# A change to a kernel

A Trainium2 kernel in raw Bass. Each change is traced through the code before it is run; then its result is given, and at the end why.

## The inputs

From the reference program:

~~~python
kernel_name = 'mk_macaron_d2_jaxref_r8_a08d59'
~~~

The reference program's inputs, by name, type and shape:

~~~text
L0_attn_x: float32 [8, 256, 256]
L0_attn_W_in: float32 [1024, 256]
L0_attn_conv_w: float32 [512, 4]
L0_attn_conv_b: float32 [512]
L0_attn_Wx: float32 [160, 512]
L0_attn_dt_ln_w: float32 [128]
L0_attn_b_ln_w: float32 [16]
L0_attn_c_ln_w: float32 [16]
L0_attn_Wdt: float32 [512, 128]
L0_attn_dt_bias: float32 [512]
L0_attn_A: float32 [512, 16]
L0_attn_D: float32 [512]
L0_attn_Wout: float32 [256, 512]
L0_ffn_gate_w: float32 [16, 256]
L0_ffn_w13: float32 [16, 352, 256]
L0_ffn_w2: float32 [16, 256, 176]
L0_ffn_sw13: float32 [704, 256]
L0_ffn_sw2: float32 [256, 352]
L1_attn_Wq: float32 [256, 256]
L1_attn_bq: float32 [256]
L1_attn_Wk: float32 [256, 256]
L1_attn_bk: float32 [256]
L1_attn_Wv: float32 [256, 256]
L1_attn_bv: float32 [256]
L1_attn_Wo: float32 [256, 256]
L1_attn_bo: float32 [256]
L1_ffn_SU_ug: float32 [256]
L1_ffn_SU_dp: float32 [1024]
L1_ffn_Wscale_ug: float32 [2048]
L1_ffn_Wscale_dp: float32 [256]
L1_ffn_W_up: float32 [1024, 256]
L1_ffn_W_gate: float32 [1024, 256]
L1_ffn_W_down: float32 [256, 1024]
~~~

## The kernel

This version passes the check below. Parts that the changes do not touch are left out, as marked.

~~~python
from contextlib import ExitStack
import numpy as np
import concourse.bass as bass
from concourse import mybir
F32 = mybir.dt.float32
F32R = mybir.dt.float32r
ALU = mybir.AluOpType
ACT = mybir.ActivationFunctionType
AX_X = mybir.AxisListType.X
P = 128
BATCH, SEQ, HID = 8, 256, 256
TOK = BATCH * SEQ
# ... lines 13 to 15 left out
KB = HID // P
# ... lines 17 to 24 left out
IN, NST, KCONV, RANK = 512, 16, 4, 128
IB = IN // P
XP = RANK + 2 * NST
HEADS, HD = 16, 16
MASKED = -1e30
class Sem:
    def __init__(self, k, name, per=0, credit=0, passes=0, total=0):
        self.per, self.key = per, k.kind + name
        key = self.key
        if key in k.used:
            self.sem, self.base = k.used[key]
        else:
            self.sem, self.base = k.ctx.enter_context(k.nc.semaphore(key)), credit
            if credit:
                k.credits.append(self)
        k.used[key] = self.sem, self.base + (total or passes * per)
    def at(self, count, it=0):
        v = it * self.per + (count + self.base)
        assert not isinstance(v, int) or v > 0, (self.key, count, it)
        return v
class Kern:
    def __init__(self, nc, ctx):
        self.nc, self.ctx, self.kind, self.credits, self.used = nc, ctx, "", [], {}
        self.base = 20480
        self.psum = ctx.enter_context(nc.psum_tensor("psum", [P, 8, 512], F32))
        self.X = self.keep("X", [P, TILES, HID])
# ... lines 51 to 57 left out
        self.xst = self.keep("x_stage", [P, 2, 2, HID])
# ... lines 59 to 62 left out
        self.half = self.keep("minus_half", [P, 16])
# ... lines 64 to 74 left out
        self.s_half = Sem(self, "half")
# ... lines 76 to 79 left out
    def at(self, name, shape, dt, off):
        return self.nc.alloc_sbuf_tensor_at(name, list(shape), dt, offset=off)
    def keep(self, name, shape, dt=F32):
        t = self.at(name, shape, dt, self.base)
        self.base += -(-4 * int(np.prod(shape[1:])) // 32) * 32
        return t
class Arena:
    def __init__(self, k, tag):
        self.k, self.tag, self.off = k, tag, k.arena
    def new(self, name, shape, dt=F32, over=None):
        off = self.off if over is None else over
        t = self.k.at(self.tag + name, shape, dt, off)
        end = off + -(-4 * int(np.prod(shape[1:])) // 32) * 32
# ... lines 93 to 96 left out
    at = tile * P
# ... lines 98 to 114 left out
class Tail:
# ... lines 116 to 118 left out
        self.two = False
# ... lines 120 to 152 left out
        c, self.two = NCH - 1, True
# ... lines 154 to 170 left out
        self.two = False
    def bank(self, p=1):
# ... lines 173 to 242 left out
        for kb in range(KB):
# ... lines 244 to 271 left out
    def choose(self, e, c, bank, part=None):
# ... lines 273 to 311 left out
    def store_gates(self, e, table, chunks=range(NCH)):
        for c in chunks:
            cols = slice(c * CHUNK, (c + 1) * CHUNK)
# ... lines 315 to 318 left out
    def sync(self, e):
# ... lines 320 to 323 left out
        for p in range(2):
            e.wait_ge(self.s_add.sem, self.s_add.at(p + 1, NCH - 1))
            rows = slice((TILES - 4 + 2 * p) * P, (TILES - 2 + 2 * p) * P)
# ... lines 327 to 329 left out
    def pool(self, e, c, slot):
        if slot in (0, 2) and not self.last:
# ... lines 332 to 336 left out
            if c < self.by_act:
                e.tensor_tensor(k.rs[:, p, :], k.rs[:, p, :], k.half[:, 0:2], ALU.pow).then_inc(self.s_pw.sem, 1)
# ... lines 339 to 342 left out
            else:
                e.tensor_tensor(k.rs[:, p, :], k.rs[:, p, :], k.half[:, 0:2], ALU.pow).then_inc(self.s_rs.sem, 1)
# ... lines 345 to 398 left out
class Glu:
    WCOLS = 2 * KB * P + HID
# ... lines 401 to 412 left out
    def __init__(self, k, tag, sizes, pack, gates, before, tail, handed=False):
# ... lines 414 to 417 left out
        self.tiles, G = sum(sizes), max(sizes)
        self.G = G
        self.before, self.tail = before, tail
# ... lines 421 to 493 left out
    def first(self, e, tiles=None):
# ... lines 495 to 501 left out
    def piece(self, e, j):
# ... lines 503 to 506 left out
        at, cols = i % self.PIECES, slice(c * CHUNK, (c + 1) * CHUNK)
# ... lines 508 to 543 left out
    def gu(self, e, j):
# ... lines 545 to 552 left out
        cols = slice(c * CHUNK, (c + 1) * CHUNK)
        for half in range(2):
            for kb in range(KB):
                w = slice((half * KB + kb) * P, (half * KB + kb + 1) * P)
                m = three(e, k.psum[:, b + half, :], self.wH[slot][:, w], self.wL[slot][:, w],
                          k.xH[:, kb, cols], k.xL[:, kb, cols], kb == 0, kb == KB - 1)
            m.then_inc((self.s_gu if half else self.s_gs).sem, 1)
    def down(self, e, j):
# ... lines 561 to 564 left out
        w, slot, end = slice(2 * KB * P, 2 * KB * P + HID), self.tile(j) % self.G, t == self.sizes[g] - 1
        for n in range(4):
            rows = slice(n * P, (n + 1) * P)
            m = three(e, self.sums(n // 2)[:, (n % 2) * HID:(n % 2 + 1) * HID], self.hH[:, j % 2, rows],
# ... lines 569 to 754 left out
        t, ps = self.tail, self.k.psum
# ... lines 756 to 779 left out
        t, ps = self.tail, self.k.psum
# ... lines 781 to 833 left out
class Reentry(Entry):
# ... lines 835 to 837 left out
    def pe(self, e, j):
# ... lines 839 to 843 left out
        if self.LOGITS.get(j) == 0:
# ... lines 845 to 851 left out
class Scan:
# ... lines 853 to 868 left out
    def __init__(self, k, tag, ins, before, tail, table):
        self.k, self.ins, self.before, self.tail, self.table = k, ins, before, tail, table
# ... lines 871 to 897 left out
        W = KB * 2 * IN
# ... lines 899 to 910 left out
        at = a.off
        self.raw = new("w_raw", [P, W])
        self.wL = new("w_lo", [P, W], F32R, over=at)
        self.wH = new("w_hi", [P, W], F32R)
        self.Wx, self.Wdt, self.Wout = new("Wx", [P, IB, XP]), new("Wdt", [P, IN]), new("Wout", [P, IB, HID])
        self.taps, self.Dd = new("taps", [P, IB, KCONV, P]), new("D_diag", [P, IB, P])
        self.hp = new("conv_in", [P, 2, 2, SEQ + KCONV - 1])
# ... lines 918 to 936 left out
    def unit(q):
        c, r = divmod(q, 2 * NST)
        return c, r // NST, r % NST
    def job(self, q):
        c, r = divmod(q, self.UNITS)
        name, ahead, *half = self.JOBS.get(r, (None, 0))
        if c == NCH - 1 and r in self.LAST:
            name, ahead, *half = self.LAST[r]
        if c == 0 and r in self.START:
            name, ahead, *half = self.START[r]
        part = half[0] if half else None
# ... lines 948 to 967 left out
    def sync(self, e):
        for q in range(self.N):
            c, h, n = self.unit(q)
# ... lines 971 to 984 left out
    def early(self, e):
        e.wait_ge(self.s_load.sem, 16 * self.LOADS)
        w, step = self.raw.shape[1] // 4, self.PACE
        for n in range(4):
            if n % 2 == 0:
                e.wait_ge(self.prev.s_hL.sem, self.prev.s_hL.at(step + 1))
                step += 1
            e.tensor_copy(self.wH[:, n * w:(n + 1) * w], self.raw[:, n * w:(n + 1) * w]).then_inc(self.s_wh.sem, 1)
        e.wait_ge(self.s_wh.sem, self.s_wh.at(4))
        for n in range(4):
            if n % 2 == 0:
                e.wait_ge(self.prev.s_hL.sem, self.prev.s_hL.at(step + 1))
                step += 1
            e.tensor_tensor(self.wL[:, n * w:(n + 1) * w], self.raw[:, n * w:(n + 1) * w],
                            self.wH[:, n * w:(n + 1) * w].bitcast(F32), ALU.subtract).then_inc(self.s_wl.sem, 1)
        e.memset(self.mean[0][:], 1.0 / RANK).then_inc(self.s_one.sem, 1)
        e.memset(self.eps[:], EPS).then_inc(self.s_one.sem, 1)
        e.memset(self.hp[:, :, :, 0:KCONV - 1], 0.0).then_inc(self.s_one.sem, 1)
        for m in range(IB):
            e.wait_ge(self.prev.s_hL.sem, self.prev.s_hL.at(step + 1))
            step += 1
            for tap in range(KCONV):
                e.tensor_scalar(self.taps[:, m, tap, :], self.k.ident[:], self.cw[:, m, tap:tap + 1], None,
                                ALU.mult).then_inc(self.s_diag.sem, 1)
        for m in range(IB):
            e.tensor_scalar(self.Dd[:, m, :], self.k.ident[:], self.D[:, m:m + 1], None,
                            ALU.mult).then_inc(self.s_diag.sem, 1)
    def pool(self, e):
        def inputs(q):
            c, h, n = self.unit(q)
# ... lines 1015 to 1059 left out
    def lost(self, e, c, h):
        b, m = 2 * c + h, slice(2 * h, 2 * h + 2)
# ... lines 1062 to 1064 left out
    def step(self, e, c, h):
        b, m = 2 * c + h, slice(2 * h, 2 * h + 2)
# ... lines 1067 to 1069 left out
    def times_u(self, e, c, h):
        b, m = 2 * c + h, slice(2 * h, 2 * h + 2)
# ... lines 1072 to 1080 left out
    def first_steps(self, e):
        m = slice(0, 2)
# ... lines 1083 to 1115 left out
    def tensor(self, e):
        k, ps = self.k, self.k.psum
        def project(c, m, bank):
            cols = slice(c * CHUNK, (c + 1) * CHUNK)
            self.before.ready(e, c)
            for kb in range(KB):
                w = slice(kb * 2 * IN + m * P, kb * 2 * IN + (m + 1) * P)
# ... lines 1123 to 1125 left out
        def conv(c, m, bank, part):
            e.wait_ge(self.s_hp.sem, self.s_hp.at(4 * c + m + 1))
            for tap in range(2 * part, 2 * part + 2):
                x = e.matmul(ps[:, bank, :].rearrange("p (s t) -> p s t", s=2), self.taps[:, m, tap, :],
                             self.hp[:, m % 2, :, tap:tap + SEQ], start=(tap == 0), stop=(tap == KCONV - 1))
# ... lines 1131 to 1148 left out
        def output(c, p, bank):
            e.wait_ge(self.s_yg.sem, self.s_yg.at(2 * c + 2))
            for j in range(2):
                rows = slice((2 * p + j) * P, (2 * p + j + 1) * P)
                for ib in range(IB):
                    x = e.matmul(ps[:, bank, j * HID:(j + 1) * HID], self.yg[:, ib, rows], self.Wout[:, ib, :],
# ... lines 1155 to 1205 left out
        def spread(q):
            c, h, n = self.unit(q)
# ... lines 1208 to 1214 left out
        for q in range(self.N):
            c, h, n = self.unit(q)
# ... lines 1217 to 1229 left out
            for m in self.DIAG.get(q % self.UNITS, ()):
# ... lines 1231 to 1234 left out
        for i, bank in enumerate(self.ENDS):
# ... lines 1236 to 1238 left out
    def scalar(self, e):
        k, ps = self.k, self.k.psum
# ... lines 1241 to 1243 left out
        def first_tap(i):
            e.wait_ge(self.s_hp.sem, self.s_hp.at(i + 1))
            e.activation(self.u(0, i).rearrange("p (s t) -> p s t", s=2), self.hp[:, i % 2, :, 0:SEQ], ACT.Copy,
# ... lines 1247 to 1321 left out
        def decays(q):
            c, h, n = self.unit(q)
# ... lines 1324 to 1342 left out
        for it, bank in ((("h0", 0), 0), (("h1", 0), 1), (("v0", 0), None), (("h2", 0), 2), (("v1", 0), None),
                         (("h3", 0), 3), (("v2", 0), None), (("v3", 0), None)):
# ... lines 1345 to 1376 left out
    def vector(self, e):
        k, ps = self.k, self.k.psum
        def convolve(i):
# ... lines 1380 to 1382 left out
            for tap in range(1, KCONV):
                x, w = self.hp[:, i % 2, :, tap:tap + SEQ], self.cw[:, i, tap:tap + 1]
# ... lines 1385 to 1394 left out
        def weigh(q):
            st = self.st[q % self.NBUF]
            e.wait_ge(self.s_scan.sem, self.s_scan.at(q + 1))
            e.wait_ge(self.s_C.sem, self.s_C.at(q + 1))
            e.tensor_tensor(st[:], st[:], ps[:, 6, :].unsqueeze(1).broadcast_to([P, 2, CHUNK]), ALU.mult).then_inc(self.s_z.sem, 1)
        def gate(c, h):
            b, m = 2 * c + h, slice(2 * h, 2 * h + 2)
            e.wait_ge(self.s_y.sem, self.s_y.at(NST * (b + 1)))
            e.wait_ge(self.s_sg.sem, self.s_sg.at(4 * c + 2 * h + 2))
            if c:
                e.wait_ge(self.s_o.sem, self.s_o.at(4 * c))
            e.tensor_tensor(self.yg[:, m, :], ps[:, 4:6, :], self.sg[:, m, :], ALU.mult).then_inc(self.s_yg.sem, 1)
        def add(c, p, bank=self.BANK):
            e.wait_ge(self.s_o.sem, self.s_o.at(4 * c + 2 * p + 2))
            x = k.X[:, 4 * c + 2 * p:4 * c + 2 * p + 2, :].rearrange("p j f -> p (j f)")
            e.tensor_tensor(x, x, ps[:, bank, :], ALU.add).then_inc(self.tail.s_add.sem, 1)
        def low(c, p):
            self.tail.home = ps[:, self.BANK, :]
            self.tail.low(e, c, p)
            self.tail.home = None
        tail = self.before
        self.prev.freed(e)
        e.wait_ge(self.s_load.sem, 16 * self.LOADS)
        e.tensor_copy(self.pick[:], self.eye[:])
        for b in range(2):
            e.tensor_copy(self.bc[64:P, b, :], self.eye[64:P, 0:1].broadcast_to([64, CHUNK]))
        for i in range(IB):
            convolve(i)
        for p in range(2):
            tail.stats(e, NCH - 1, p)
        for p in range(2):
            tail.norm(e, NCH - 1, p)
        self.normed(e, 0, 0)
        tail.both(e, NCH - 1, 0)
        self.normed(e, 0, 1)
        e.memset(ps[:, 0:4, :].rearrange("p b (s t) -> p (b s) t", s=2)[:, :, 0], 0.0).then_inc(self.s_zero.sem, 1)
        e.wait_ge(self.s_nm.sem, self.s_nm.at(2))
        e.tensor_copy(self.bc[0:2 * NST, 0, :], self.wt[1][:]).then_inc(self.s_bH.sem, 1)
        self.rows_lo(e, 0)
        tail.both(e, NCH - 1, 1)
        self.first_steps(e)
        e.wait_ge(self.s_b0.sem, self.s_b0.at(1))
        e.wait_ge(self.s_dtu.sem, self.s_dtu.at(1))
        e.tensor_tensor(self.st[0][:], self.dtu[:, 0:2, :], ps[:, self.BANK, :].unsqueeze(1).broadcast_to([P, 2, CHUNK]),
                        ALU.mult).then_inc(self.s_m.sem, 1)
        for q in range(self.N):
            c, r = divmod(q, self.UNITS)
            scan(q)
            if c and r in (4, 12):
                add(c - 1, 0 if r == 4 else 1)
            if c == NCH - 1 and r in (14, 20):
                low(0, r // 20)
            weigh(q)
            if q and r % NST == 0:
                gate((q - 1) // self.UNITS, 0 if r else 1)
            if c == NCH - 1 and r in (5, 12):
                self.tail.stats(e, 0, int(r == 12))
        gate(NCH - 1, 1)
        for p in range(2):
            self.tail.stats(e, 1, p)
        for p in range(2):
            add(NCH - 1, p, self.ENDS[p])
        if not self.next:
            self.tail.final(self.tail.dve, e)
class Attention:
    UNITS = 8
    N = NCH * UNITS
    ROWS = 3 * HD + 2
    PAIRS = HEADS // 2
    JOBS = {(0, 1): ("v1", 0), (1, 1): ("q0", 1), (2, 0): ("ln0", -1), (2, 1): ("k0", 1), (3, 1): ("out1", -1),
            (4, 1): ("q1", 1), (5, 1): ("k1", 1), (6, 0): ("ln1", -1), (6, 1): ("v0", 1), (7, 1): ("out0", 0)}
    BANK = 7
    def __init__(self, k, tag, ins, before, tail, rows, fixed):
        self.k, self.ins, self.before, self.tail = k, ins, before, tail
        self.rows, self.fixed = rows, fixed
        k.kind = tag
        self.s_load, self.s_wh, self.s_wl = Sem(k, "load"), Sem(k, "wh"), Sem(k, "wl")
        self.s_fix, self.s_kept, self.s_fill = Sem(k, "fix"), Sem(k, "kept"), Sem(k, "fill")
        self.s_one, self.s_bo = Sem(k, "one"), Sem(k, "bo")
        self.s_in, self.s_hi, self.s_lo = Sem(k, "in"), Sem(k, "hi"), Sem(k, "lo")
        self.s_row = [Sem(k, f"row{i}") for i in range(2)]
        self.s_stack = [[Sem(k, f"stack{i}_{kb}") for kb in range(KB)] for i in range(2)]
        self.s_SA, self.s_S, self.s_nA, self.s_nB = Sem(k, "SA"), Sem(k, "S"), Sem(k, "nA"), Sem(k, "nB")
        self.s_eA, self.s_exp, self.s_rec = Sem(k, "eA"), Sem(k, "exp"), Sem(k, "rec")
        self.s_p, self.s_T = Sem(k, "p"), Sem(k, "T")
        self.s_pt01, self.s_pt2, self.s_pv = Sem(k, "pt01"), Sem(k, "pt2"), Sem(k, "pv")
        self.s_vp, self.s_v = Sem(k, "vp"), Sem(k, "v")
        self.s_oH, self.s_oL, self.s_out = Sem(k, "oH"), Sem(k, "oL"), Sem(k, "out")
        self.prior, last = {}, ("v1", 0)
        for c in range(NCH):
            for u in range(self.UNITS):
                for slot in range(2):
                    job = self.job(c, u, slot)
                    if job:
                        self.prior[job], last = last, job
        self.prior["out1", NCH - 1] = last
        a = Arena(k, tag)
        new = a.new
        self.pt = new("pT", [P, 2, 3, CHUNK])
        self.p0, self.p1 = new("p0", [P, 3, 4, P]), new("p1", [P, 3, 4, SEQ])
        self.v = new("v", [P, 4, self.PAIRS, 3 * HD])
        assert a.off <= k.arena + Glu.FFN_LOW
        a.off = k.arena + Glu.FFN_LOW
        self.st = [new(f"stack{i}", [P, KB, 4, CHUNK], F32R) for i in range(2)]
        W = KB * HID
        self.wH, self.wL = new("w_hi", [P, 4 * W], F32R), new("w_lo", [P, 4 * W], F32R)
        assert a.off <= Glu.early_at(k)
        a.off = Glu.ffn_raw_at(k)
        self.raw, self.mraw = new("w_raw", [P, 4 * W]), new("mask_raw", [P, P])
        assert a.off <= k.nc.sbuf_usable_end
        own = Arena(k, tag)
        own.off = k.gate_at
        new = own.new
        self.mask, self.one = new("mask", [P, P], F32R), new("ident_r", [P, P], F32R)
        self.bo = new("bo", [P, HID])
        self.bq, self.bk, self.bv = new("bq", [P, KB]), new("bk", [P, KB]), new("bv", [P, KB])
        self.bqs = new("bq_scaled", [P, KB])
        self.nm = new("neg_max", [P, 3, 8])
        self.sum, self.rec = new("p_sum", [P, 3, 8]), new("recip", [P, 3, 8])
        assert own.off <= k.gate_at + 4 * TOK
        acc = Arena(k, tag)
        acc.off = k.acc_at
        self.fix = [acc.new(n, [64, CHUNK], t) for n, t in (("fix", F32), ("fix_hi", F32R), ("fix_lo", F32R))]
        acc.off = k.acc_at
        self.oH, self.oL = acc.new("o_hi", [P, KB, CHUNK], F32R), acc.new("o_lo", [P, KB, CHUNK], F32R)
        self.stH, self.stL = acc.new("rows_hi", [P, 2, CHUNK], F32R), acc.new("rows_lo", [P, 2, CHUNK], F32R)
    LOADS = 10
    def job(self, c, u, slot):
        name, ahead = self.JOBS.get((u, slot), (None, 0))
        if not name or name == "v1" and c == 0 or name == "out1" and c == 0 or c + ahead >= NCH:
            return None
        return name, c + ahead
    @staticmethod
# ... lines 1528 to 1533 stand in the diff
    def read(self, e):
        e.wait_ge(self.s_pv.sem, self.s_pv.at(self.N))
    def freed(self, e):
        e.wait_ge(self.s_out.sem, self.s_out.at(2 * NCH))
    def norm_of(self, c):
        return (self.tail, c) if c >= 0 else (self.before, NCH - 1)
    def guest(self, part, e, c, slot):
        tail, c = self.norm_of(c)
        tail.home = self.k.psum[:, self.BANK, :]
        {"pe": tail.pe, "act": tail.act, "low": tail.low}[part](e, c, slot)
        tail.home = None
    def load(self, e):
        i = self.ins
        for n, w in enumerate(("Wq", "Wk", "Wv", "Wo")):
            e.dma_start(self.raw[:, n * KB * HID:(n + 1) * KB * HID], i[w]).then_inc(self.s_load.sem, 16)
        for dst, name in ((self.mraw, "mask"), (self.bq, "bq"), (self.bk, "bk"), (self.bv, "bv"), (self.fix[0], "fixed")):
            e.dma_start(dst[:], i[name]).then_inc(self.s_load.sem, 16)
        e.dma_start(self.bo[:], i["bo"].partition_broadcast(P)).then_inc(self.s_load.sem, 16)
    def sync(self, e):
        self.prev.prev.freed(e)
        e.wait_ge(self.prev.s_wH.sem, self.prev.s_wH.at(FFN_TILES))
        e.wait_ge(self.prev.s_wL.sem, self.prev.s_wL.at(FFN_TILES))
        self.load(e)
        e.wait_ge(self.s_fix.sem, self.s_fix.at(2))
        for i in range(2):
            e.dma_start(self.fixed[i], self.fix[1 + i][:].bitcast(F32)).then_inc(self.s_kept.sem, 16)
        e.wait_ge(self.s_kept.sem, self.s_kept.at(32))
        for kb in range(KB):
            for half in range(2):
                r = 64 * half + 3 * HD
                e.dma_start(self.st[0][r:r + 2, kb, :, :].bitcast(F32),
                            self.fixed[0][32:34, :].unsqueeze(1).broadcast_to([2, 4, CHUNK])
                            ).then_inc(self.s_fill.sem, 16)
                for i in range(2):
                    rows = self.fixed[i][8 * kb:8 * kb + 8, :].rearrange("(m two) t -> two m t", two=2)
                    e.dma_start(self.st[1][r + i:r + i + 1, kb, :, :].bitcast(F32),
                                rows[half:half + 1, :, :]).then_inc(self.s_fill.sem, 16)
        for c in range(NCH):
            for kb in range(KB):
                n = KB * c + kb
                for i in range(2):
                    e.wait_ge(self.s_lo.sem, self.s_lo.at(2 * n + i + 1))
                    for part, tile in enumerate((self.stH, self.stL)):
                        e.dma_start(self.rows[part, i, c, kb * P:(kb + 1) * P, :],
                                    tile[:, i, :].bitcast(F32)).then_inc(self.s_row[i].sem, 16)
                for i in range(2):
                    e.wait_ge(self.s_row[i].sem, self.s_row[i].at(32 * (n + 1)))
                    if c and i == 0:
                        e.wait_ge(self.s_S.sem, self.s_S.at(8 * (c - 1) + 4 * kb + 4))
                    for part, r in zip(((0, 1, 0), (0, 0, 1))[i], (0, HD, 2 * HD)):
                        src = self.rows[part, i, c, kb * P:(kb + 1) * P, :].rearrange("(m h d) t -> h d m t", h=2, d=HD)
                        for half in range(2):
                            at = 64 * half + r
                            e.dma_start(self.st[i][at:at + HD, kb, :, :].bitcast(F32), src[half]).then_inc(self.s_stack[i][kb].sem, 16)
        if self.tail.last:
            self.tail.sync(e)
    def pool(self, e):
        def bias(c):
            e.wait_ge(self.before.s_xs.sem, self.before.s_xs.at(2, c))
            x = self.k.X[:, 4 * c:4 * c + 4, :]
            e.tensor_tensor(x, x, self.bo[:].unsqueeze(1).broadcast_to([P, 4, HID]), ALU.add).then_inc(self.s_bo.sem, 1)
        def divide(n):
            e.wait_ge(self.s_rec.sem, self.s_rec.at(n + 1))
            r = n % 3
            for at, p, w in ((0, self.p0[:, r, :, :], P), (4, self.p1[:, r, :, :], SEQ)):
                m = e.tensor_tensor(p, p, self.rec[:, r, at:at + 4].unsqueeze(2).broadcast_to([P, 4, w]), ALU.mult)
            m.then_inc(self.s_p.sem, 1)
        e.wait_ge(self.s_load.sem, self.s_load.at(16 * self.LOADS))
        for c in range(NCH - 1):
            bias(c)
        self.prev.freed(e)
        e.memset(self.v[:], 0.0).then_inc(self.s_one.sem, 1)
        divide(0)
        for n in range(self.N):
            c, u = divmod(n, self.UNITS)
            if n + 1 < self.N:
                divide(n + 1)
            if u in (0, 4):
                tail, tc = self.norm_of(c - 1)
                tail.pool(e, tc, u // 2)
            if c == 0 and u == 6:
                bias(NCH - 1)
    def vacant(self, e, job):
        name, c = self.prior[job]
        n = int(name[-1])
        if name in ("q0", "k0", "q1", "k1"):
            e.wait_ge(self.s_lo.sem, self.s_lo.at(self.block(name, c) + 1))
        elif name in ("v0", "v1"):
            e.wait_ge(self.s_v.sem, self.s_v.at(2 * c + n + 1))
        elif name in ("out0", "out1"):
            e.wait_ge(self.tail.s_add.sem, self.tail.s_add.at(n + 1, c))
        else:
            tail, c = self.norm_of(c)
            e.wait_ge(tail.s_xL.sem, tail.s_xL.at(n + 1, c))
    @staticmethod
    def block(name, c):
        return 4 * c + ("q0", "k0", "q1", "k1").index(name)
    def project(self, e, name, c, bank):
        k, which, kb = self.k, "qk".index(name[0]), int(name[1])
        cols = slice(c * CHUNK, (c + 1) * CHUNK)
        self.before.ready(e, c)
        for b in range(KB):
            wH, wL = (w[:, kb * P:(kb + 1) * P] for w in self.weight(which, b))
            m = three(e, k.psum[:, bank, :], wH, wL, k.xH[:, b, cols], k.xL[:, b, cols], b == 0, b == KB - 1)
        m.then_inc(self.s_in.sem, 1)
    def beside_pe(self, e, j):
        if j == 15:
            e.wait_ge(self.s_wl.sem, self.s_wl.at(1))
            self.project(e, "q0", 0, 4)
        if j == 16:
            self.project(e, "k0", 0, 7)
        if j == 18:
            e.wait_ge(self.s_lo.sem, self.s_lo.at(2))
    def tensor(self, e):
        k, ps = self.k, self.k.psum
        def values(c, p, bank):
            self.before.ready(e, c)
            for j in range(2):
                cols = slice(c * CHUNK + (2 * p + j) * P, c * CHUNK + (2 * p + j + 1) * P)
                for b in range(KB):
                    m = three(e, ps[:, bank, j * HID:(j + 1) * HID], k.xH[:, b, cols], k.xL[:, b, cols],
                              *self.weight(2, b), j == 0 and b == 0, j == 1 and b == KB - 1)
            m.then_inc(self.s_vp.sem, 1)
        def output(c, p):
            e.wait_ge(self.s_oL.sem, self.s_oL.at(4 * c + p + 3))
            for j in range(2):
                cols = slice((2 * p + j) * P, (2 * p + j + 1) * P)
                for b in range(KB):
                    m = three(e, ps[:, self.BANK, j * HID:(j + 1) * HID], self.oH[:, b, cols], self.oL[:, b, cols],
                              *self.weight(3, b), j == 0 and b == 0, j == 1 and b == KB - 1)
            m.then_inc(self.s_out.sem, 1)
        def job(c, u, slot):
            it = self.job(c, u, slot)
            if not it:
                return
            self.vacant(e, it)
            name, c = it
            n = int(name[-1])
            if name[0] in "qk":
                self.project(e, name, c, self.BANK)
            elif name[0] == "v":
                values(c, n, self.BANK)
            elif name[0:3] == "out":
                output(c, n)
# ... lines 1678 to 1702 stand in the diff
            m.then_inc(self.s_S.sem, 1)
        def turn(n):
            e.wait_ge(self.s_p.sem, self.s_p.at(n + 1))
            for t in range(3):
                if n and t < 2:
                    e.wait_ge(self.s_pt01.sem, self.s_pt01.at(2 * n - 1 + t))
                elif n:
                    e.wait_ge(self.s_pt2.sem, self.s_pt2.at(n))
                for x in range(4):
                    if t == 2:
                        block = self.p1[:, n % 3, x, P:]
                    elif x % 2:
                        block = self.p1[:, n % 3, 2 * t + x // 2, 0:P]
                    else:
                        block = self.p0[:, n % 3, 2 * t + x // 2, :]
# ... lines 1718 to 1726 stand in the diff
                    if t == 0 and x % 2 == 0:
# ... lines 1728 to 1741 stand in the diff
        self.project(e, "q1", 0, 3)
        self.project(e, "k1", 0, 4)
        scores(1)
        self.prev.taken(e, NCH - 1)
        values(0, 0, 5)
        values(0, 1, self.BANK)
        for n in range(self.N):
            c, u = divmod(n, self.UNITS)
            if n + 2 < self.N:
                scores(n + 2)
            job(c, u, 0)
            if n == 0:
                e.wait_ge(self.s_lo.sem, self.s_lo.at(4))
                e.wait_ge(self.s_v.sem, self.s_v.at(1))
            turn(n)
            if n:
                weigh(n - 1)
            job(c, u, 1)
        weigh(self.N - 1)
        self.next.gu(e, 0)
        c = NCH - 1
        self.vacant(e, ("out1", c))
        output(c, 1)
    def beside_act(self, e, j):
        W = KB * HID
        if j == 12:
            e.wait_ge(self.s_load.sem, self.s_load.at(16 * self.LOADS))
            e.activation(self.wH[:, 0:W], self.raw[:, 0:W], ACT.Copy, scale=HD ** -0.5)
        if j == 13:
            e.activation(self.wH[:, W:], self.raw[:, W:], ACT.Copy).then_inc(self.s_wh.sem, 1)
        if j == 16:
            self.rows_hi(e, "q0", 0, 4)
        if j == 17:
            self.rows_hi(e, "k0", 0, 7)
    def beside_dve(self, e, j):
        W = KB * HID
        if j == 13:
            e.wait_ge(self.s_load.sem, self.s_load.at(16 * self.LOADS))
            e.tensor_scalar(self.bqs[:], self.bq[:], HD ** -0.5, None, ALU.mult)
            e.tensor_copy(self.mask[:], self.mraw[:])
            e.tensor_copy(self.one[:], self.k.ident[:])
            e.tensor_copy(self.fix[1][:], self.fix[0][:]).then_inc(self.s_fix.sem, 1)
            e.wait_ge(self.s_fix.sem, self.s_fix.at(1))
            e.tensor_tensor(self.fix[2][:], self.fix[0][:], self.fix[1][:].bitcast(F32),
                            ALU.subtract).then_inc(self.s_fix.sem, 1)
        if j == 14:
            e.wait_ge(self.s_wh.sem, self.s_wh.at(1))
            e.scalar_tensor_tensor(self.wL[:, 0:W], self.raw[:, 0:W], HD ** -0.5, self.wH[:, 0:W].bitcast(F32),
                                   ALU.mult, ALU.subtract)
            e.tensor_tensor(self.wL[:, W:], self.raw[:, W:], self.wH[:, W:].bitcast(F32),
                            ALU.subtract).then_inc(self.s_wl.sem, 1)
        if j == 16:
            self.rows_lo(e, "q0", 0, 4)
        if j == 17:
            self.rows_lo(e, "k0", 0, 7)
    def rows_hi(self, e, name, c, bank):
        n, i, kb = self.block(name, c), "qk".index(name[0]), int(name[1])
        e.wait_ge(self.s_in.sem, self.s_in.at(n + 1))
        if n >= 2:
            e.wait_ge(self.s_row[i].sem, self.s_row[i].at(32 * (n // 2)))
        bias = (self.bqs, self.bk)[i]
        e.activation(self.stH[:, i, :], self.k.psum[:, bank, :], ACT.Identity,
                     bias=bias[:, kb:kb + 1]).then_inc(self.s_hi.sem, 1)
    def rows_lo(self, e, name, c, bank):
        n, i, kb = self.block(name, c), "qk".index(name[0]), int(name[1])
        e.wait_ge(self.s_hi.sem, self.s_hi.at(n + 1))
        bias = (self.bqs, self.bk)[i]
        e.scalar_tensor_tensor(self.stL[:, i, :], self.k.psum[:, bank, :], bias[:, kb:kb + 1],
                               self.stH[:, i, :].bitcast(F32), ALU.add, ALU.subtract).then_inc(self.s_lo.sem, 1)
    def scalar(self, e):
        k, ps = self.k, self.k.psum
        def values_out(c, p, bank):
            e.wait_ge(self.s_vp.sem, self.s_vp.at(2 * c + p + 1))
            if c:
                e.wait_ge(self.s_pv.sem, self.s_pv.at(8 * c - 2 + 2 * p))
            else:
                e.wait_ge(self.s_one.sem, self.s_one.at(1))
            v = self.v[:, 2 * p:2 * p + 2, :, :].rearrange("p a m (z d) -> p (a m) z d", d=HD)[:, :, 0:3:2, :]
            e.activation(v, ps[:, bank, :].rearrange("p (a z d) -> p a z d", z=2, d=HD), ACT.Copy).then_inc(self.s_v.sem, 1)
        def out_hi(m):
            c, kb, b, _ = self.unit(2 * m + 1)
# ... lines 1823 to 1825 left out
            e.activation(self.oH[:, kb, b * SEQ:(b + 1) * SEQ], ps[:, 6, 0:SEQ], ACT.Identity,
                         bias=self.bv[:, kb:kb + 1]).then_inc(self.s_oH.sem, 1)
# ... lines 1828 to 1839 left out
        def exps(n, part):
# ... lines 1841 to 1851 left out
            for x in range(4):
                m = e.activation(self.p1[:, n % 3, x, :], ps[:, 1 + x // 2, x % 2 * SEQ:(x % 2 + 1) * SEQ], ACT.Exp,
                                 bias=self.nm[:, n % 3, 4 + x:5 + x], accum_out=self.sum[:, n % 3, 4 + x:5 + x])
            m.then_inc(self.s_exp.sem, 1)
# ... lines 1856 to 1888 left out
    def vector(self, e):
        k, ps = self.k, self.k.psum
        def out_lo(m):
            c, kb, b, _ = self.unit(2 * m + 1)
            e.wait_ge(self.s_oH.sem, self.s_oH.at(m + 1))
            at = slice(b * SEQ, (b + 1) * SEQ)
            e.scalar_tensor_tensor(self.oL[:, kb, at], ps[:, 6, 0:SEQ], self.bv[:, kb:kb + 1],
# ... lines 1896 to 1921 left out
        def recip(n):
            e.wait_ge(self.s_exp.sem, self.s_exp.at(n + 1))
# ... lines 1924 to 1966 left out
class Prep:
    NB = 2 * INTER // 512
    UP = HID ** -0.5
    DOWN = INTER ** -0.5
    def __init__(self, k, ins, pack, moe):
# ... lines 1972 to 1984 left out
        self.ug, self.dn = new("ug", [P, KB, 2 * INTER]), new("dn", [P, FFN_TILES, HID])
        self.had = new("had", [P, P])
        self.su, self.sd = new("su", [P, KB]), new("sd", [P, FFN_TILES])
        self.cu, self.cd = new("cu", [P, 2 * INTER]), new("cd", [P, HID])
        self.t1 = new("t1", [P, 2, 512])
        self.sum = new("sum", [P, KB, 512])
        self.d = [new("d", [P, FFN_TILES, HID]), self.dn]
# ... lines 1992 to 2048 left out
        for kb, op in enumerate((ALU.add, ALU.subtract)):
# ... lines 2050 to 2052 left out
        for kb in range(KB):
# ... lines 2054 to 2057 left out
    def pool(self, e):
        step = self.PACE
        e.wait_ge(self.s_ev.sem, self.s_ev.at(self.NB + 2))
        for stage, h in enumerate((1, 2, 4)):
# ... lines 2062 to 2066 left out
            for to, op in enumerate((ALU.add, ALU.subtract)):
                e.wait_ge(self.moe.s_hL.sem, self.moe.s_hL.at(step + 1))
                step += 1
                for x in range(2):
                    rows, cols = (slice(x * n, (x + 1) * n), slice(0, f)) if h < 4 else (slice(0, 1), slice(x * f, (x + 1) * f))
# ... lines 2072 to 2081 left out
        for t in range(0, FFN_TILES, 2):
# ... lines 2083 to 2085 left out
            e.tensor_tensor(self.d[1][:, t:t + 2, :], self.d[1][:, t:t + 2, :],
                            self.cd[:].unsqueeze(1).broadcast_to([P, 2, HID]), ALU.mult).then_inc(self.s_d.sem, 1)
def program(nc, ins, out, stages=6):
    with ExitStack() as ctx:
# ... lines 2090 to 2095 left out
        rows = nc.dram_tensor("attn_rows", [2, 2, NCH, HID, CHUNK], F32, kind="Internal").ap()
# ... lines 2097 to 2126 left out
        def _(e):
            for s in k.credits:
                e.sem_inc(s.sem, s.base)
            e.dma_start(k.ident[:], ins["ident"]).then_inc(k.s_const.sem, 16)
            entry.chunk(e, 0)
            e.dma_start(k.gw[:], ins["gate_w"]).then_inc(k.s_const.sem, 16)
            e.dma_start(k.fold[:], ins["add_parts"]).then_inc(k.s_const.sem, 16)
            moe.first(e, range(1))
            entry.chunk(e, 1)
            moe.first(e, range(1, 2))
            for c in range(2, NCH):
                entry.chunk(e, c)
            moe.first(e, range(2, MOE_G))
            prep.load(e)
            def meanwhile(e):
                prep.store(e)
                parts[1].load(e)
            moe.sync(e, meanwhile)
            for p in parts[1:]:
                p.sync(e)
        @block.gpsimd
        def _(e):
            e.memset(k.half[:], -0.5).then_inc(k.s_half.sem, 1)
            e.wait_ge(k.s_half.sem, k.s_half.at(1))
            entry.pool(e)
            prep.pool(e)
            parts[1].early(e)
            for p in parts:
                p.pool(e)
        @block.vector
        def _(e):
            entry.vector(e)
            e.wait_ge(k.s_const.sem, 48)
            e.tensor_copy(k.gwp[:, :, 0:NEXP], k.gw[:]).then_inc(k.s_init.sem, 1)
            e.wait_ge(k.s_init.sem, k.s_init.at(1))
            e.tensor_tensor(k.gwp[:, :, NEXP:], k.gw[:], k.gwp[:, :, 0:NEXP].bitcast(F32),
                            ALU.subtract).then_inc(k.s_init.sem, 1)
            for p in parts:
                p.vector(e)
        @block.scalar
        def _(e):
            for p in [entry] + parts:
                p.scalar(e)
        @block.tensor
        def _(e):
            e.wait_ge(k.s_const.sem, 48)
            for p in [entry] + parts:
                p.tensor(e)
def blocks(w, n=P):
    return w.reshape(-1, n, w.shape[-1]).transpose(1, 0, 2)
def layout(inputs):
    a = {n: np.asarray(v) for n, v in inputs.items()}
    f32 = np.float32
    out = {"x": a["L0_attn_x"], "ident": np.eye(P, dtype=f32)}
    out["add_parts"] = np.tile(np.eye(NEXP, dtype=f32), (2, 1))
    out["gate_w"] = blocks(a["L0_ffn_gate_w"].T)
    w13, sw13 = a["L0_ffn_w13"], a["L0_ffn_sw13"]
    full, own = MOE_TILES * P, 2 * EINT
    parts = []
    for half in range(2):
        w = np.zeros((full, HID), f32)
        w[:own] = sw13[half * own:(half + 1) * own]
        w[own:FEAT] = w13[:, half * EINT:(half + 1) * EINT, :].reshape(-1, HID)
        parts.append(w.reshape(MOE_TILES, P, KB, P).transpose(0, 3, 2, 1).reshape(MOE_TILES, P, KB * P))
    d = np.zeros((full, HID), f32)
    d[:own] = a["L0_ffn_sw2"].T
    d[own:FEAT] = a["L0_ffn_w2"].transpose(0, 2, 1).reshape(-1, HID)
    parts.append(d.reshape(MOE_TILES, P, HID))
    out["moe_pack"] = np.concatenate(parts, axis=2)
    out["ones"] = np.ones(CHUNK, f32)
    out["W_in"] = blocks(a["L0_attn_W_in"].T).reshape(P, -1)
    out["Wx"] = blocks(a["L0_attn_Wx"].T)
    out["Wdt"] = a["L0_attn_Wdt"].T
    out["Wout"] = blocks(a["L0_attn_Wout"].T)
    out["conv_w"] = blocks(a["L0_attn_conv_w"])
    for name in ("conv_b", "dt_bias", "D"):
        out[name] = a["L0_attn_" + name].reshape(-1, P).T
    out["A"] = blocks(a["L0_attn_A"])
    out["dt_ln"] = a["L0_attn_dt_ln_w"].reshape(P, 1)
    out["bc_ln"] = np.concatenate([a["L0_attn_b_ln_w"], a["L0_attn_c_ln_w"]]).reshape(2 * NST, 1)
# ... lines 2207 to 2216 stand in the diff
    fixed = np.zeros((64, CHUNK), f32)
    fixed[:HEADS] = np.tile(-slopes[:, None] * (SEQ - 1 - np.arange(SEQ, dtype=f32))[None, :], (1, 2))
    fixed[32:] = 1.0
    out["fixed"] = fixed
    out["mask"] = np.where(np.arange(P)[None, :] > np.arange(P)[:, None], MASKED, 0.0).astype(f32)
    had = np.ones((1, 1), f32)
    while had.shape[0] < P:
        had = np.block([[had, had], [had, -had]])
    out["had"] = had
    out["ffn_ug"] = blocks(np.concatenate([a["L1_ffn_W_gate"].T, a["L1_ffn_W_up"].T], axis=1))
    out["ffn_dn"] = blocks(a["L1_ffn_W_down"].T)
    out["su_ug"] = a["L1_ffn_SU_ug"].reshape(-1, P).T
    out["su_dp"] = a["L1_ffn_SU_dp"].reshape(-1, P).T
    out["c_ug"] = np.concatenate([a["L1_ffn_Wscale_ug"][INTER:], a["L1_ffn_Wscale_ug"][:INTER]])
    out["c_dp"] = a["L1_ffn_Wscale_dp"]
    return {n: np.ascontiguousarray(v, dtype=v.dtype) for n, v in out.items()}
def kernel(**inputs):
    import concourse.bacc as bacc
    from concourse.bass_utils import run_bass_kernel_spmd
    nc = bacc.Bacc("TRN2", target_bir_lowering=False, num_devices=1)
    arrays = layout(inputs)
    ins = {n: nc.dram_tensor(n, list(v.shape), mybir.dt.from_np(v.dtype), kind="ExternalInput").ap()
           for n, v in arrays.items()}
    out = nc.dram_tensor("out", [BATCH, SEQ, HID], F32, kind="ExternalOutput").ap()
    program(nc, ins, out)
    return run_bass_kernel_spmd(nc, [arrays], core_ids=[0]).results[0]["out"]
~~~

## The check

Each version is built for the chip and then run in the instruction-level simulator with its race detector on. The run must end, and the outputs must be finite and agree with the reference within bounds. A version can fail by a data race, a semaphore race, a deadlock, NaN or inf, wrong values, a read of memory that it has not written, or a refusal by the build. The simulator fills memory that was never written with NaN and refuses most reads of bytes that still belong to an earlier tile. The race detector takes semaphore waits and drains, with what follows from them, as order. Queue order serves between TensorE's matmuls and transposes, except in the row-tile case below; on another engine it does not order a compute instruction's write after an earlier compute instruction's read, whatever the distance. It also counts as data races, when nothing orders them, two engines on one PSUM bank and 32-partition quadrant, reads included; two matmuls from different row tiles of one tiling mode into one bank and quadrant; and two Pool instructions in which different Q7 cores both read or both write the same 16 partitions, the cores being counted from each operand's start partition. A wait on an engine's compute instruction covers its earlier compute instructions. Most reads of SBUF or PSUM bytes last written under another tensor's name are refused, padding included.

## Change 1, to the kernel above

~~~diff
--- before.py
+++ after.py
@@ -1528,6 +1528,9 @@
     def unit(n):
         c, u = divmod(n, 8)
         return c, u // 4, u // 2 % 2, u % 2
+    def head(self, y, g):
+        half, x = y // 2, 2 * g + y % 2
+        return slice(64 * half, 64 * half + self.ROWS), x
     def weight(self, which, kb):
         at = (which * KB + kb) * HID
         return self.wH[:, at:at + HID], self.wL[:, at:at + HID]
@@ -1678,25 +1681,24 @@
             else:
                 self.guest("pe", e, c, 2 * n + 1)
         def scores(n):
-            c, kb, b, half = self.unit(n)
-            r = slice(64 * half, 64 * half + self.ROWS)
+            c, kb, b, g = self.unit(n)
             if n % 4 == 0:
                 for i in range(2):
                     e.wait_ge(self.s_stack[i][kb].sem, self.s_stack[i][kb].at(96 * (c + 1)))
             if n:
                 e.wait_ge(self.s_eA.sem, self.s_eA.at(n))
+                e.wait_ge(self.s_exp.sem, self.s_exp.at(n))
             q, kk = self.st
-            for x in range(4):
-                e.matmul(ps[:, 0, x * P:(x + 1) * P], q[r, kb, x, b * SEQ:b * SEQ + P],
-                         kk[r, kb, x, b * SEQ:b * SEQ + P], start=(x == 0), stop=False)
+            for y, z in ((0, 2), (1, 3), (2, 0), (3, 1)):
+                r, x = self.head(y, g)
+                e.matmul(ps[:, 0, y * P:(y + 1) * P], q[r, kb, x, b * SEQ:b * SEQ + P],
+                         kk[r, kb, x, b * SEQ:b * SEQ + P], start=(y == 0), stop=False)
+                r, x = self.head(z, g)
+                e.matmul(ps[:, 1 + z // 2, z % 2 * SEQ:(z % 2 + 1) * SEQ], q[r, kb, x, b * SEQ + P:(b + 1) * SEQ],
+                         kk[r, kb, x, b * SEQ:(b + 1) * SEQ], start=(z % 2 == 0), stop=False)
             m = e.matmul(ps[:, 0, :].rearrange("p (x t) -> p x t", x=4), self.one[:],
                          self.mask[:].unsqueeze(1).broadcast_to([P, 4, P]), start=False, stop=True)
             m.then_inc(self.s_SA.sem, 1)
-            if n:
-                e.wait_ge(self.s_exp.sem, self.s_exp.at(n))
-            for x in range(4):
-                e.matmul(ps[:, 1 + x // 2, x % 2 * SEQ:(x % 2 + 1) * SEQ], q[r, kb, x, b * SEQ + P:(b + 1) * SEQ],
-                         kk[r, kb, x, b * SEQ:(b + 1) * SEQ], start=(x % 2 == 0), stop=False)
             for y in range(2):
                 m = e.matmul(ps[:, 1 + y, :].rearrange("p (x t) -> p x t", x=2)[:, :, P:], self.one[:],
                              self.mask[:].unsqueeze(1).broadcast_to([P, 2, P]), start=False, stop=True)
@@ -1718,9 +1720,9 @@
                     m = e.transpose(ps[:, 3 + t, x * P:(x + 1) * P], block, k.ident[:])
                 m.then_inc(self.s_T.sem, 1)
         def weigh(n):
-            c, kb, b, half = self.unit(n)
+            c, kb, b, g = self.unit(n)
             e.wait_ge(self.s_v.sem, self.s_v.at(2 * c + b + 1))
-            if n > 1 and half == 0:
+            if n > 1 and g == 0:
                 e.wait_ge(self.s_oL.sem, self.s_oL.at(n // 2))
             for t in range(2):
                 for x in range(4):
@@ -1728,14 +1730,14 @@
                         e.wait_ge(self.s_pt01.sem, self.s_pt01.at(2 * n + x // 2 + 1))
                     elif x == 0:
                         e.wait_ge(self.s_pt2.sem, self.s_pt2.at(n + 1))
-                    v = self.v[:, 2 * b + t, 4 * kb + x, half * HD:(half + 2) * HD]
+                    v = self.v[:, 2 * b + t, 4 * kb + x, g * HD:(g + 2) * HD]
                     at = 32 * x
                     if t == 0:
                         m = e.matmul(ps[at:at + 32, 6, 0:SEQ], v, self.pt[:, n % 2, x // 2, x % 2 * SEQ:(x % 2 + 1) * SEQ],
-                                     start=(half == 0), stop=False)
+                                     start=(g == 0), stop=False)
                     else:
                         m = e.matmul(ps[at:at + 32, 6, P:SEQ], v, self.pt[:, n % 2, 2, x * P:(x + 1) * P],
-                                     start=False, stop=(half == 1))
+                                     start=False, stop=(g == 1))
             m.then_inc(self.s_pv.sem, 1)
         e.wait_ge(self.s_fill.sem, self.s_fill.at(16 * 6 * KB))
         scores(0)
@@ -2207,10 +2209,12 @@
     out["mean_bc"] = np.kron(np.eye(2, dtype=f32), np.full((NST, NST), 1.0 / NST, f32))
     out["state_pick"] = np.zeros((P, 2 * NST), f32)
     out["state_pick"][:4 * NST] = np.tile(np.eye(2 * NST, dtype=f32), (2, 1))
+    order = np.arange(HID).reshape(KB, 2, 2, 2, HD).transpose(0, 3, 2, 1, 4).reshape(-1)
+    heads = {"Wv": a["L1_attn_Wv"][:, order], "Wo": a["L1_attn_Wo"][order], "bv": a["L1_attn_bv"][order]}
     for name in "qkvo":
-        out["W" + name] = blocks(a["L1_attn_W" + name]).reshape(P, -1)
+        out["W" + name] = blocks(heads.get("W" + name, a["L1_attn_W" + name])).reshape(P, -1)
     for name in "qkv":
-        out["b" + name] = a["L1_attn_b" + name].reshape(-1, P).T
+        out["b" + name] = heads.get("b" + name, a["L1_attn_b" + name]).reshape(-1, P).T
     out["bo"] = a["L1_attn_bo"]
     first = 2.0 ** (-2.0 ** -(np.log2(HEADS) - 3))
     slopes = np.array([first * first ** i for i in range(HEADS)], dtype=f32)
~~~

### Trace

1. The hunks, in order.
- `head(y, g)`: a new helper giving rows `64*(y//2)` to `+ROWS` and slot `x = 2*g + y%2`.
- `scores`: `half` becomes `g` and the fixed `r` goes. The `s_exp` wait moves above all matmuls. Bank 0 and bank 1/2 matmuls are interleaved by pairs `(y, z)`, with rows and slot from `head`. It touches, among others, PSUM banks 0, 1, 2, `st[0]`, `st[1]`, `s_eA`, `s_exp`, `s_SA`.
- `weigh`: `half` is renamed `g` in the `s_oL` wait, the `v` slice and the start/stop flags.
- `layout`: the columns of `Wv`, the rows of `Wo` and `bv` are permuted by `order`.

2. What `head` yields. `ROWS = 3*HD + 2 = 50`. For y = 0, 1 the rows are 0:50, and for y = 2, 3 they are 64:114. With g = 0 the slots are x = 0, 1, 0, 1; with g = 1 they are 2, 3, 2, 3. The tile `st` is `[P, KB, 4, CHUNK]`, so every index is in range. `sync` fills both halves of every `kb` from the `s_stack` DMAs (`at = 64 * half + r`) and the `s_fill` DMAs (`r = 64 * half + 3 * HD`). The wait `s_stack[i][kb].at(96 * (c + 1))` counts 3 parts × 2 halves × 16 = 96, so both halves have landed before unit `n % 4 == 0`. The reads are of written bytes.

3. The moved `s_exp` wait. It now stands before the first write to banks 1 and 2, as the interleave needs. Can it block forever? `exps` increments `s_exp` once per unit after its four activations, which read the scores of unit n−1, issued earlier on TensorE. `s_SA` of unit n now comes after that wait. The ScalarE and VectorE order in lines 1856 to 1888 and 1896 to 1966 is left out, so a cycle through `s_SA` is not judged here.

4. The TensorE stream for n = 0 (c = 0, kb = 0, b = 0, g = 0). Each matmul writes 128 output partitions, so all four quadrants.
- M1: bank 0 cols 0:128, rows 0:50, start true.
- M2: z = 2, bank 2 cols 0:256, rows 64:114, start true.
- M3: bank 0 cols 128:256, rows 0:50.
- M4: z = 3, bank 2 cols 256:512, rows 64:114.
- M5: y = 2, bank 0 cols 256:384, rows 64:114.
- M6: z = 0, bank 1 cols 0:256, rows 0:50, start true.
- M7: y = 3, bank 0 cols 384:512, rows 64:114.
- M8: z = 1, bank 1 cols 256:512, rows 0:50.
- Then the 128-row mask matmul into bank 0, and the two into banks 1 and 2.
A middle unit (n = 5, g = 1) and the last unit have the same banks and rows, with x = 2, 3.

5. Accumulation flags. Bank 0 gets `start` only at y = 0, its first write; M3, M5 and M7 go to disjoint columns whose bits M1 cleared. Bank 2 gets `start` at z = 2, which comes before z = 3. Bank 1 gets it at z = 0, before z = 1. The Trainium skill, "PSUM — Partial Sum Buffer", states that a first matmul clears the written-bits of its own bank only. The interleaved starts in banks 1 and 2 therefore leave bank 0's bits alone, and the mask matmuls add onto set bits. The flags are consistent.

6. Row tiles in each bank. The Trainium skill, "TensorE: Matmul & The Clock Gate", states that the row position of a tile follows from the partition where the operands start. Operands of 50 partitions starting at 0 and at 64 are thus two row tiles of the same size. Bank 1 receives M6 and M8, both from rows 0:50. Bank 2 receives M2 and M4, both from rows 64:114. Bank 0 receives M1 and M3 from rows 0:50, then M5 and M7 from rows 64:114. Does anything order M3 before M5? Between them stands only M4, itself in the 64 row tile. Neither M1 nor M3 carries `then_inc`, and the loop has no `wait_ge` or drain. The first increment is `m.then_inc(self.s_SA.sem, 1)` on the mask matmul, after M7. The waits at the head of `scores` precede M1, and for n = 0 only the `s_stack` waits apply. The check gives no weight to queue order across row tiles of one tiling mode in one bank and quadrant. It counts two matmuls from different row tiles of one tiling mode into one bank and quadrant as a race. The PSUM page of the Trainium skill says the same: different row tiles may not access one bank at once, software must synchronise them, and disjoint columns do not help. In the earlier code a unit used one `r` for all bank 0 writes. The next unit, in the other half, began behind `s_eA.at(n)`, a ScalarE count that by its name follows the reading of bank 0 (the incrementing line is left out). The new loop puts both halves inside one unit with no wait, so M3 and M5 in bank 0 are an unordered pair, already in `scores(0)`.

7. The 128-row mask matmuls follow 64-row matmuls into the same bank. They use all 128 rows, a different tiling mode, and the race rule names one tiling mode. Queue order covers them.

8. Head mapping. The stack rearrange `(m h d)` places head 8kb + 2m + h at slot m, half h. Position y of unit g now holds head 8kb + 2(2g + y%2) + y//2 = 8kb + 4g + 2(y%2) + y//2. Banks 1/2 position z uses the same `head`, so `p0` and `p1` agree by position. `weigh` reads pair `4*kb + x` and, through `0:3:2` in `values_out`, sub-block z = g; the zero block lies between. So new column (kb, y, g, d) must hold that head. `order` reshapes to (kb, a, b, c, d) and transposes to (kb, c, b, a, d), so new (kb, i, j, l) holds old head 8kb + 4l + 2j + i. With y = 2i + j and l = g this is 8kb + 4g + 2(y%2) + y//2. For kb = 0, g = 1, y = 2 both give head 5. `bv` and the rows of `Wo` use the same `order`. The alibi rows sit in `st[1]` by slot and half and travel with the head. The values match.

9. `weigh` keeps its counts: `s_oL.at(n // 2)` for even n > 1, with start at g = 0 and stop at g = 1. The rename alters nothing. Array shapes in `layout` are unchanged, so no space grows.

10. Weighing. The mapping, flags, bounds and fills close in steps 2, 5, 8 and 9. A hang through the earlier `s_exp` wait is not shown by the printed lines, and that wait first applies at n = 1, after the pair below. The pair M3 and M5 of step 6 exists on every schedule and arrives in the first call, `scores(0)`. The forecast is a data race: two row tiles writing PSUM bank 0 with nothing ordering them.

Verdict before the run: it fails with a data race (chance of passing: 10 in 100).

### Result

The version failed with a data race.

~~~text
PsumBankConflict: PSUM bank conflict (core 0): PE WRITE(psum) and the earlier PE WRITE(psum) both use PSUM bank 0, partitions 0-31, and nothing orders them: the earlier instruction is PE instruction #6604 and engine PE is only synchronized with PE instructions through #6577. PSUM collision: two Tensor Engine matmuls from different row tiles (stationary operands at SBUF partitions 0 and 64, tiling mode 64x128) write the same PSUM bank quadrant (partitions 0-127 and 0-127) without ordering. The PE array runs different row tiles of one tiling mode concurrently; on trn2 this is NRT error 1004 (PSUM_COLLISION) at 4 or more fp32 columns per matmul and silently wrong sums at 1-2 columns.
Prior Instruction I-18247 :  PE Matmult out=[dt.float32@psum_set+128:[[4096, 128], [1, 128]]] in=[dt.float32r@attn_stack1_178_set+512:[[4096, 50], [1, 128]], dt.float32r@attn_stack0_177_set+512:[[4096, 50], [1, 128]]] start_tensor_calc=False stop_tensor_calc=False tile_size=(64, 128) tile_position=(0, 0) 
Current Instruction I-18249 :  PE Matmult out=[dt.float32@psum_set+256:[[4096, 128], [1, 128]]] in=[dt.float32r@attn_stack1_178_set+262144:[[4096, 50], [1, 128]], dt.float32r@attn_stack0_177_set+262144:[[4096, 50], [1, 128]]] start_tensor_calc=False stop_tensor_calc=False tile_size=(64, 128) tile_position=(64, 0) 
~~~

## Trying a fix

Step 6 found this pair: prior I-18247 (#6604, `psum_set+128`, rows from 0) is M3, current I-18249 (`psum_set+256`, rows from 64) is M5, both in bank 0. PE is synchronized only through #6577. A repair needs a completion wait between them; M3's own semaphore keeps the interleave.

~~~diff
--- before.py
+++ after.py
@@ -1479,4 +1479,5 @@
         self.s_p, self.s_T = Sem(k, "p"), Sem(k, "T")
         self.s_pt01, self.s_pt2, self.s_pv = Sem(k, "pt01"), Sem(k, "pt2"), Sem(k, "pv")
+        self.s_rt = Sem(k, "rt")
         self.s_vp, self.s_v = Sem(k, "vp"), Sem(k, "v")
         self.s_oH, self.s_oL, self.s_out = Sem(k, "oH"), Sem(k, "oL"), Sem(k, "out")
@@ -1692,6 +1693,10 @@
             for y, z in ((0, 2), (1, 3), (2, 0), (3, 1)):
                 r, x = self.head(y, g)
-                e.matmul(ps[:, 0, y * P:(y + 1) * P], q[r, kb, x, b * SEQ:b * SEQ + P],
-                         kk[r, kb, x, b * SEQ:b * SEQ + P], start=(y == 0), stop=False)
+                if y == 2:
+                    e.wait_ge(self.s_rt.sem, self.s_rt.at(n + 1))
+                m = e.matmul(ps[:, 0, y * P:(y + 1) * P], q[r, kb, x, b * SEQ:b * SEQ + P],
+                             kk[r, kb, x, b * SEQ:b * SEQ + P], start=(y == 0), stop=False)
+                if y == 1:
+                    m.then_inc(self.s_rt.sem, 1)
                 r, x = self.head(z, g)
                 e.matmul(ps[:, 1 + z // 2, z % 2 * SEQ:(z % 2 + 1) * SEQ], q[r, kb, x, b * SEQ + P:(b + 1) * SEQ],
~~~

M3 now counts `s_rt` once per unit, and M5 waits for `n + 1`; that wait covers M1 as well, so M5 and M7 follow both. Across units, `s_eA.at(n)` likely covers M7. In the score matmuls, banks 1 and 2 each keep one row tile within `scores`. The new semaphore takes one of the 256 on the core, of which some are reserved. The main risk is the earlier `s_exp` wait: left-out ScalarE or VectorE order could turn it into a deadlock that the race hid. A pass is the likelier end. Chance of passing: 80 in 100.

The patched version passed the check.

The run confirms that a counted wait between M3 and M5 removes the race, and that the earlier `s_exp` wait does not deadlock in the simulator; the patched version was not run on a chip. The patch cures the fault: M5 waits for M3's completion. The sentence that a repair needs such a wait was too strict: the rule is also met where a bank is written from one row tile only, as banks 1 and 2 are by the score matmuls. It gives up overlap between them, and holds M6 to M8 back too. That `s_eA` covers M7 was marked likely, its increment being left out.

## Why change 1 failed

The rule comes from the message and the check: different row tiles of one tiling mode may not write one bank and quadrant unordered, even at disjoint columns. Before the change, one `r` served all four bank 0 score matmuls of a unit, and the next unit waited on `s_eA.at(n)`. On a chip, writes that overlap in time risk error 1004 at this width (not run on a chip).

The trace in hindsight. Step 6 decided it: it named the pair that the message reports and placed it in `scores(0)`, which the message's slot and bank fit. Step 3 left a hang unjudged because the ScalarE and VectorE order is left out; the patched version keeps `s_exp.at(n)` above the matmuls and passes, so no deadlock arises in the simulator. Step 6 took the increment of `s_eA` from its name, as it said. Its sentence that the earlier code used one `r` for all bank 0 writes of a unit holds for the score matmuls only: the mask matmul reads all 128 rows of `self.one`. The patched version also keeps `head`, `order`, the start flags and the mask matmuls, which agrees with steps 5, 7 and 8, in the simulator only.

To carry over. When a change makes matmuls take operands from different start partitions, list bank and row tile for each one. Wherever one PSUM bank and quadrant is written from two row tiles of one tiling mode, look for what orders them: an increment on the earlier matmul, or on a later compute instruction of its engine, and a wait before the later matmul, directly or through another engine's waits; a drain between them serves as well.
